# A change to a kernel

A Trainium2 kernel in raw Bass. Each change is traced through the code before it is run; then its result is given, and at the end why.

## The inputs

From the reference program:

~~~python
kernel_name = 'mk_conv_preact_d4_conv_nhwc192_r2_9f517b'
~~~

The reference program's inputs, by name, type and shape:

~~~text
x: float32 [4, 32, 32, 96]
L0_conv_in_proj_weight: float32 [384, 96]
L0_conv_out_proj_weight: float32 [96, 192]
L0_conv_x_proj_weight: float32 [4, 44, 192]
L0_conv_dt_projs_weight: float32 [4, 192, 12]
L0_conv_dt_projs_bias: float32 [4, 192]
L0_conv_A_logs: float32 [768, 16]
L0_conv_Ds: float32 [768]
L0_conv_out_norm_weight: float32 [192]
L0_conv_out_norm_bias: float32 [192]
L2_conv_in_proj_w: float32 [384, 96]
L2_conv_in_proj_b: float32 [384]
L2_conv_conv_w: float32 [192, 1, 3, 3]
L2_conv_conv_b: float32 [192]
L2_conv_x_proj_w: float32 [38, 192]
L2_conv_dt_proj_w: float32 [192, 6]
L2_conv_dt_proj_b: float32 [192]
L2_conv_A_log: float32 [192, 16]
L2_conv_Ds: float32 [192]
L2_conv_ln_g: float32 [192]
L2_conv_ln_b: float32 [192]
L2_conv_out_proj_w: float32 [96, 192]
L2_conv_out_proj_b: float32 [96]
L3_conv_in_proj_weight: float32 [384, 96]
L3_conv_out_proj_weight: float32 [96, 192]
L3_conv_x_proj_weight: float32 [4, 44, 192]
L3_conv_dt_projs_weight: float32 [4, 192, 12]
L3_conv_dt_projs_bias: float32 [4, 192]
L3_conv_A_logs: float32 [768, 16]
L3_conv_Ds: float32 [768]
L3_conv_out_norm_weight: float32 [192]
L3_conv_out_norm_bias: float32 [192]
~~~

## The kernel

This version passes the check below. Parts that the changes do not touch are left out, as marked.

~~~python
from contextlib import ExitStack, contextmanager
import concourse.bass as bass
from concourse import mybir
F32 = mybir.dt.float32
BF16 = mybir.dt.bfloat16
ALU = mybir.AluOpType
ACT = mybir.ActivationFunctionType
B, H, W, C = 4, 32, 32, 96
L = H * W
DI = 192
NS = 16
HALF = 512
BLK = 64
NBLK = DI // BLK
NP = NS // 2
RING = 3
ROUND = 12582912.0
GN_EPS = 1e-5
def halves():
    return [(i, slice(i * HALF, (i + 1) * HALF)) for i in range(L // HALF)]
@contextmanager
def cleared(nc):
    sems = []
    with ExitStack() as ctx:
        yield ctx, sems
    nc.clear_and_free_semaphores(sems)
    nc.all_engine_barrier()
def group_norm(nc, name, x_cm, g_cm, group_mean):
    with cleared(nc) as (ctx, sems):
        def sb(n, shape):
            return ctx.enter_context(nc.sbuf_tensor(f"{name}_{n}", shape, F32))
        def sem(n):
            sems.append(nc.alloc_semaphore(name=f"{name}_{n}"))
            return sems[-1]
# ... lines 35 to 43 left out
        ps = ctx.enter_context(nc.psum_tensor(f"{name}_ps", [C, 2, HALF], F32))
# ... lines 45 to 51 left out
            def chained(ins):
                done[0] += 1
                ins.then_inc(dve_step, 1)
                dve.wait_ge(dve_step, done[0])
# ... lines 56 to 76 left out
        def _(pe):
            pe.wait_ge(dve_step, n_stats)
            nc.tensor.matmul(ps[:, 0, 0:B], group_mean, mv[:, :, 0], start=True, stop=True).then_inc(means_ready, 1)
            pe.wait_ge(dve_step, n_stats + 4)
            nc.tensor.matmul(ps[:, 1, 0:B], group_mean, spread[:, :], start=True, stop=True).then_inc(vars_ready, 1)
        @block.scalar
        def _(act):
            act.preload_act_table_set("natural_log_exp_and_others")
            act.wait_ge(dve_step, n_stats + 5)
            nc.scalar.activation(logv[:, :], vare[:, :], ACT.Ln).then_inc(logs, 1)
            act.wait_ge(logs, 1)
            nc.scalar.activation(rstd[:, :], logv[:, :], ACT.Exp, scale=-0.5).then_inc(roots, 1)
def motif_layer(nc, x_cm, g_cm, ident, cols):
    with cleared(nc) as (ctx, sems):
        def sb(n, shape=(128, W, C)):
            return ctx.enter_context(nc.sbuf_tensor(f"motif_{n}", list(shape), F32))
        def sem(n):
            sems.append(nc.alloc_semaphore(name=f"motif_{n}"))
            return sems[-1]
        f, below, base, own, right, diag, cross, acc, val, rnd = (
            sb(n) for n in ("f", "below", "base", "own", "right", "diag", "cross", "acc", "val", "rnd"))
        ps = ctx.enter_context(nc.psum_tensor("motif_ps", [128, 8, HALF], F32))
# ... lines 99 to 123 left out
        def _(act):
            for k in range(banks_in):
                a, z = k * per_bank, min((k + 1) * per_bank, W)
                act.wait_ge(turned, k + 1)
                nc.scalar.copy(f[:, a:z, :], ps[:, k % 8, 0:(z - a) * C]).then_inc(f_ready, 1)
        @block.sync
        def _(sp):
            sp.wait_ge(below_ready, 1)
            sp.wait_ge(f_ready, banks_in)
            sp.dma_start(below[0:127, :, :], f[1:128, :, :]).then_inc(below_ready, 16)
        even, odd, mask = cols[:, 0:1], cols[:, 1:2], cols[:, 2:3]
        R, S = H - 2, C - 2
# ... lines 136 to 138 left out
            def chained(ins):
                done[0] += 1
                ins.then_inc(dve_step, 1)
                dve.wait_ge(dve_step, done[0])
            def floored(dst, a, b, rows, chans):
                d, v, r = (t[:, rows, chans] for t in (dst, val, rnd))
                chained(nc.vector.scalar_tensor_tensor(out=v, in0=a, scalar=0.5, in1=b, op0=ALU.mult, op1=ALU.mult))
                chained(nc.vector.tensor_scalar(r, v, ROUND, None, ALU.add))
                chained(nc.vector.tensor_scalar(r, r, ROUND, None, ALU.subtract))
                chained(nc.vector.tensor_tensor(v, r, v, ALU.is_gt))
                chained(nc.vector.tensor_tensor(d, r, v, ALU.subtract))
# ... lines 150 to 175 left out
    def __init__(self, keys):
        self.index = {k: i for i, (k, _) in enumerate(keys)}
        self.buf = dict(keys)
        self.nth, count = {}, [0, 0]
        for k, b in keys:
            self.nth[k] = count[b]
            count[b] += 1
        self.count, self.total = count, len(keys)
def scan_layer(nc, name, x_cm, g_cm, ident, cols_e, hbm, orders, dirs, rank, eps):
    assert orders == dirs == 1
    NJ = -(-dirs * NBLK // 2)
    NT = dirs * NP * NBLK
    RANKS = dirs * rank
    INJECT0 = NBLK + 1
    rows_of = [min(128, dirs * DI - 128 * j) for j in range(NJ)]
    with cleared(nc) as (ctx, sems):
        def sb(n, shape, dt=F32):
            return ctx.enter_context(nc.sbuf_tensor(f"{name}_{n}", shape, dt))
        def sem(n):
            sems.append(nc.alloc_semaphore(name=f"{name}_{n}"))
            return sems[-1]
# ... lines 197 to 211 left out
        pick = sb("pick", [128, 2 * NS, BLK], BF16)
# ... lines 213 to 230 left out
        bc = sb("bc", [128, dirs, L], BF16)
# ... lines 232 to 235 left out
        delta2 = sb("delta2", [128, dirs * NBLK, L])
        du2 = sb("du2", [128, dirs * NBLK, L])
        decay = sb("decay", [128, 2, L])
        inject = sb("inject", [128, 2, L])
        state = sb("state", [128, RING, L])
# ... lines 241 to 244 left out
        y_ps = ctx.enter_context(nc.psum_tensor(f"{name}_y_ps", [128, 3, HALF], F32))
        work0 = ctx.enter_context(nc.psum_tensor(f"{name}_work0", [128, L], F32))
        work1 = ctx.enter_context(nc.psum_tensor(f"{name}_work1", [128, L], F32))
        c_ps = ctx.enter_context(nc.psum_tensor(f"{name}_c_ps", [128, HALF], F32))
# ... lines 249 to 268 left out
        def wait_work(eng, b, key):
            eng.wait_ge(work_ready, b * uses.total + uses.index[key] + 1)
        def free_work(ins, key):
            ins.then_inc(work_free[uses.buf[key]], 1)
        def turn(b, o):
            return b * orders + o
# ... lines 275 to 294 left out
        def _(pe):
            pe.wait_ge(weights, 16 * len(loads))
            pe.wait_ge(set_up, n_setup)
            with pe.Fori(0, B) as b:
                def claim(key):
                    k = uses.buf[key]
                    pe.wait_ge(work_free[k], b * uses.count[k] + uses.nth[key] + 1)
                    return work[k]
                def product(key, rows, parts):
                    dst = claim(key)
                    for i, s in halves():
                        for n, (lhs, rhs) in enumerate(parts):
                            m = nc.tensor.matmul(dst[0:rows, s], lhs, rhs(i, s), start=(n == 0),
                                                 stop=(n == len(parts) - 1))
                    m.then_inc(work_ready, 1)
                def g_half(o):
                    img = g_cm[:, bass.ts(b, L)]
                    if o == 0:
                        return lambda i, s: img[:, s]
                    turned = img.rearrange("p (h w) -> p w h", w=W)
                    return lambda i, s: turned[:, i * (W // 2):(i + 1) * (W // 2), :]
                for o in range(orders):
# ... lines 317 to 342 left out
                    def spread_b(g, d, p):
                        G = it * dirs * NP + g
                        pe.wait_ge(bc_ready, it * dirs + d + 1)
                        pe.wait_ge(injected, (G - 1) * NBLK + INJECT0)
                        for i, s in halves():
                            m = nc.tensor.matmul(work[g % 2][:, s], pick[:, 2 * p:2 * p + 2, :], bc[:, d, s],
                                                 start=True, stop=True)
                        m.then_inc(b_ready, 1)
                    def spread_c(g, d, p):
                        G = it * dirs * NP + g
                        for i, s in halves():
                            pe.wait_ge(c_copied, G * 2 + i + 1)
                            nc.tensor.matmul(c_ps[:, :], pick[:, NS + 2 * p:NS + 2 * p + 2, :], bc[:, d, s],
                                             start=True, stop=True).then_inc(c_ready, 1)
                    def sum_states(t, c):
                        pe.wait_ge(multiplied, it * NT + t + 1 + RING + 1)
                        for i, s in halves():
                            src = read[:, t % RING, s]
                            if c < 2:
                                lhs = fold[:, BLK * (1 - c):BLK * (1 - c) + 128]
                                m = nc.tensor.matmul(y_ps[:, i, :], lhs, src, start=False, stop=(t == NT - 2))
                            else:
                                m = nc.tensor.matmul(y_ps[i * BLK:(i + 1) * BLK, 2, :], fold[:, BLK:2 * BLK], src,
                                                     start=False, stop=(t == NT - 1), skip_group_check=True)
                        m.then_inc(y_added, 1)
# ... lines 368 to 393 left out
        def _(act):
# ... lines 395 to 401 left out
            with act.Fori(0, B) as b:
                for o in range(orders):
# ... lines 404 to 456 left out
                    def copy_c(g):
                        G = it * dirs * NP + g
                        act.wait_ge(multiplied, G * NBLK + 1)
                        for i, s in halves():
                            act.wait_ge(c_ready, G * 2 + i + 1)
                            nc.scalar.copy(c_rows[:, g % 2, s], c_ps[:, :]).then_inc(c_copied, 1)
# ... lines 463 to 493 left out
        def _(pool):
            with pool.Fori(0, B) as b:
                for o in range(orders):
                    it = turn(b, o)
                    for t in range(NT):
                        g = t // NBLK
                        pool.wait_ge(scanned, it * NT + t + 1 + RING)
                        if t % NBLK == 0:
                            pool.wait_ge(c_copied, (it * dirs * NP + g) * 2 + 2 + 1)
                        pool.wait_ge(y_added, it * NT + t + 1)
                        nc.gpsimd.tensor_tensor(read[:, t % RING, :], state[:, t % RING, :], c_rows[:, g % 2, :],
                                                ALU.mult).then_inc(multiplied, 1)
        @block.vector
        def _(dve):
# ... lines 508 to 512 left out
            def setup(ins):
                n[0] += 1
                ins.then_inc(set_up, 1)
# ... lines 516 to 538 left out
            with dve.Fori(0, B) as b:
                for o in range(orders):
# ... lines 541 to 566 left out
                    for j in range(NJ):
# ... lines 568 to 578 left out
                        nc.vector.tensor_tensor(du[0:r, j, :], dl, u[0:r, j, :], ALU.mult).then_inc(sp_step, 1)
                    def inject_tile(t):
                        T, (d, p, c) = it * NT + t, tiles[t]
                        if p == 0 and c == 0:
                            dve.wait_ge(du2_in[d], (it + 1) * 16 * 2 * NBLK)
                        if c == 0:
                            dve.wait_ge(b_ready, it * dirs * NP + t // NBLK + 1)
                        dve.wait_ge(scanned, T - 1 + RING)
                        nc.vector.tensor_tensor(inject[:, t % 2, :], du2[:, d * NBLK + c, :], work[p % 2][:, :],
                                                ALU.mult).then_inc(injected, 1)
                    inject_tile(0)
                    for t, (d, p, c) in enumerate(tiles):
                        T = it * NT + t
                        if t + 1 < NT:
                            inject_tile(t + 1)
                        dve.wait_ge(injected, T + 1 + INJECT0)
                        dve.wait_ge(decay_ready, T + 1)
                        dve.wait_ge(multiplied, T + 2)
                        way = slice(None, None, 1 if d == 0 else -1)
                        nc.vector.tensor_tensor_scan(state[:, t % RING, way], decay[:, t % 2, way],
                                                     inject[:, t % 2, way], 0.0, ALU.mult, ALU.add).then_inc(scanned, 1)
                dve.wait_ge(y_out, 3 * orders * (b + 1))
                dve.sem_inc(y_summed, 1)
# ... lines 602 to 616 left out
                key = ("out", 0, 0)
                wait_work(dve, b, key)
                xs = x_cm[:, bass.ts(b, L)]
                nc.vector.scalar_tensor_tensor(out=xs, in0=work[uses.buf[key]][0:C, :], scalar=out_bias[:, 0:1],
                                               in1=xs, op0=ALU.add, op1=ALU.add).then_inc(x_added, 1)
                dve.wait_ge(x_added, b + 1)
                dve.sem_inc(work_free[uses.buf[key]], 1)
TURN_TILES = 2 * NP * NBLK
GROUPS = 2 * NP
DECAYS, STATES, READS = 2, 2, 3
LAG = 3
FINISH = {("z", 0): (1, 2), ("mean", 0): (4, 5), ("z", 1): (7, 8), ("var", 0): (10, 11), ("out", 0): (28, 29)}
PREPARE = [{("u", 0): (13, 14), ("u", 1): (16, 17), ("u", 2): (19, 20), ("bc", 0): (22, 23), ("bc", 1): (25, 26),
            ("dt", 0): (31, 32), ("dt", 1): (34, 35), ("dt", 2): (37, 38)},
           {("u", 0): (4, 5), ("u", 1): (7, 8), ("bc", 0): (10, 11), ("bc", 1): (16, 17), ("dt", 0): (19, 20),
            ("u", 2): (22, 23), ("dt", 1): (28, 29), ("dt", 2): (37, 38)}]
ACT_FINISH = {("square", 0): 10, ("square", 1): 11, ("silu", 0): 12, ("rstd", 0): 15, ("affine", 0): 18,
              ("affine", 1): 19}
ACT_PREPARE = [{("hi", 0): 27, ("mid", 0): 28, ("hi", 1): 30, ("mid", 1): 33, ("exp", 0): 36, ("one", 0): 36,
# ... lines 636 to 640 left out
DVE_FINISH = {("join", 0): 3, ("join", 1): 4, ("centre", 0): 8, ("centre", 1): 9, ("scale", 0): 16, ("scale", 1): 17,
              ("gate", 0): 20, ("gate", 1): 20, ("residual", 0): 34}
DVE_PREPARE = [{("rest", 0): 27, ("lo", 0): 29, ("rest", 1): 30, ("lo", 1): 33, ("fix", 0): 38, ("part", 0): 38,
# ... lines 644 to 648 left out
POOL_PREPARE = [{("delta", 0): 38, ("delta", 1): 41, ("delta", 2): 45},
                {("delta", 0): 36, ("delta", 1): 39, ("delta", 2): 45}]
FINISH_STEPS = {"square", "silu", "rstd", "affine", "join", "centre", "scale", "gate", "residual"}
def steps_at(t, turn, prepare, finish={}):
    table = {**(finish if turn.finish else {}), **prepare[turn.r]}
    return [key for key, at in table.items() if at == t]
def side_uses(r, finish):
    table = {**(FINISH if finish else {}), **PREPARE[r]}
    return sorted((t, key, i) for key, ts in table.items() for i, t in enumerate(ts))
class BankUses:
    def __init__(self):
        self.head = {(key, i): n for n, (_, key, i) in enumerate(side_uses(0, False))}
        self.n_head = len(self.head) + 2
        self.body = {}
        for first in (True, False):
            n, table = 0, {}
            for r in range(2):
                sides = side_uses(r, r == 0 and not first)
                for t in range(TURN_TILES):
                    if t % NBLK == 0:
                        for i in range(2):
                            table[r, "C", t // NBLK + 1, i] = n
                            n += 1
                    for at, key, i in sides:
                        if at == t:
                            table[r, key, i] = n
                            n += 1
            self.body[first] = (table, n)
    def base(self, b, first):
        if first:
            return self.n_head
        return b * self.body[False][1] + (self.n_head + self.body[True][1] - self.body[False][1])
def cross_scan_layer(nc, name, x_cm, g_cm, ident, cols_e, hbm, rank, eps):
    DIRS, NT, RANKS = 2, TURN_TILES, 32 + rank
    NJ = DIRS * NBLK // 2
    bank = BankUses()
    with cleared(nc) as (ctx, sems):
        def sb(n, shape, dt=F32):
            return ctx.enter_context(nc.sbuf_tensor(f"{name}_{n}", shape, dt))
        def sem(n):
            sems.append(nc.alloc_semaphore(name=f"{name}_{n}"))
            return sems[-1]
# ... lines 691 to 703 left out
        pick = sb("pick", [128, 2 * NS, BLK], BF16)
# ... lines 705 to 708 left out
                 (dt_bias, "dt_bias"), (a_neg, "a_logs"), (skip_w, "skip"), (norm_w, "norm"), (w_o_a, "w_o_a"), (w_o_b, "w_o_b")]
        u = sb("u", [128, NJ, L])
        bc = sb("bc", [128, 2, DIRS, L], BF16)
        t_e, t_l, t_r, t_w = (sb(n, [128, L]) for n in ("t_e", "t_l", "t_r", "t_w"))
        delta = sb("delta", [128, NJ, L])
        du_01 = sb("du_01", [128, NJ - 1, L])
        du = [du_01[:, 0, :], du_01[:, 1, :], u[:, NJ - 1, :]]
        delta2 = sb("delta2", [128, DIRS * NBLK, L])
        du2 = sb("du2", [128, DIRS * NBLK, L])
        decay = sb("decay", [128, DECAYS, L])
        state = sb("state", [128, STATES, L])
        inject = sb("inject", [128, 2, L])
        read = sb("read", [128, READS, L])
        c_rows = sb("c_rows", [128, 2, L])
        y_a = sb("y_a", [128, L])
        y_b_ranks = sb("y_b_ranks", [BLK + RANKS, L])
        y_b, ranks = y_b_ranks[0:BLK, :], y_b_ranks[BLK:BLK + RANKS, :]
        e_of = [t_e, t_r, t_e]
        raw_of = [t_w, t_l]
        y_ps = ctx.enter_context(nc.psum_tensor(f"{name}_y_ps", [128, 3, HALF], F32))
        b_ps = [ctx.enter_context(nc.psum_tensor(f"{name}_b_ps{k}", [128, L], F32)) for k in range(2)]
        side_ps = ctx.enter_context(nc.psum_tensor(f"{name}_side_ps", [128, HALF], F32))
        y_flat = y_ps[:, 0:2, :].rearrange("p a n -> p (a n)")
        (weights, set_up, consts, ranked, side_ready, side_free, bc_hi, bc_rest, bc_mid, bc_ready, sp_abs, sp_exp, sp_one,
         sp_log, sp_part, sp_delta, sp_du, decay_ready, scanned, injected, b_ready, multiplied, y_added, y_free, y_out,
         joined, centred, squared, logged, rooted, scaled, affine, silued, gated, x_added) = (
            sem(s) for s in (
                "weights", "set_up", "consts", "ranked", "side_ready", "side_free", "bc_hi", "bc_rest", "bc_mid", "bc_ready",
                "sp_abs", "sp_exp", "sp_one", "sp_log", "sp_part", "sp_delta", "sp_du", "decay_ready", "scanned", "injected",
                "b_ready", "multiplied", "y_added", "y_free", "y_out", "joined", "centred", "squared", "logged",
                "rooted", "scaled", "affine", "silued", "gated", "x_added"))
        delta2_in = [sem(f"delta2_in{d}") for d in range(DIRS)]
        du2_in = [sem(f"du2_in{d}") for d in range(DIRS)]
        PER_DIR = 16 * 2 * NBLK
        MULT0, SCAN0, SUM0, INJECT0 = STATES + 2, DECAYS, READS, NBLK + 1
        class Turn:
            def __init__(self, b, r, first):
                self.b, self.r, self.first = b, r, first
                self.number = b * 2 + r
                self.finish = r == 0 and not first
                self.table, self.base = bank.body[first][0], bank.base(b, first)
                self.next = self.number + 1
                self.next_image = b if r == 0 else ((b + 1) % B)
                self.next_order = 1 - r
                self.done_image = b - 1 if self.finish else None
            def use(self, *key):
                return self.table[(self.r, *key)] + self.base
        class Head:
            next, next_image, next_order, done_image, finish = 0, 0, 0, None, False
            def use(self, key, i):
                return bank.head[key, i]
        class Tail:
            done_image, finish = B - 1, True
            base = bank.base(B, False)
            def use(self, key, i):
                order = [(k, h) for _, k, h in side_uses(0, True) if k in FINISH]
                return self.base + order.index((key, i))
        def over_turns(eng, turn):
            for r in range(2):
                turn(Turn(0, r, True))
            with eng.Fori(1, B) as b:
                for r in range(2):
                    turn(Turn(b, r, False))
        def wait_side(eng, n):
            eng.wait_ge(side_free, n + 2)
# ... lines 774 to 777 left out
        def _(sp):
            for t, key in loads:
                sp.dma_start(t[tuple(slice(None) for _ in t.shape)], hbm[key]).then_inc(weights, 16)
            def copy_blocks(n, q):
                j, half = q // 2, q % 2
                rows = slice(half * BLK, half * BLK + BLK)
                sp.wait_ge(sp_delta, n * NJ + j + 1)
                sp.wait_ge(sp_du, n * NJ + j + 1)
                for side in range(2):
                    to = slice(side * BLK, side * BLK + BLK)
                    sp.dma_start(delta2[to, q, :], delta[rows, j, :]).then_inc(delta2_in[q // NBLK], 16)
                    sp.dma_start(du2[to, q, :], du[j][rows, :]).then_inc(du2_in[q // NBLK], 16)
            def copies(n, running):
                if running:
                    sp.wait_ge(y_added, n * NT - NT // 2 + SUM0)
                for q in range(NBLK):
                    copy_blocks(n, q)
                sp.wait_ge(y_added, n * NT + SUM0)
                for q in range(NBLK, 2 * NBLK):
                    copy_blocks(n, q)
# ... lines 798 to 803 left out
        def _(pe):
            pe.wait_ge(weights, 16 * len(loads))
            pe.wait_ge(set_up, n_setup)
            def g_half(image, order, i):
                img = g_cm[:, bass.ts(image, L)]
                if order == 0:
                    return img[:, i * HALF:(i + 1) * HALF]
                return img.rearrange("p (h w) -> p w h", w=W)[:, i * (W // 2):(i + 1) * (W // 2), :]
            def side(turn, key, i):
                kind, j = key
                n, s = turn.use(key, i), slice(i * HALF, (i + 1) * HALF)
                if kind == "u":
                    o = turn.next_order
                    rows, parts = 128, [(w_u[:, j * 128:(j + 1) * 128], g_half(turn.next_image, o, i))]
                elif kind == "bc":
                    k = turn.next_order * 2 + j
                    wait_side(pe, turn.use(("u", 1), 1))
                    rows, parts = 128, [(w_bc_a[:, k, :], u[:, 0, s]), (w_bc_b[:, k, :], u[0:BLK, 1, s])]
                elif kind == "dt":
                    pe.wait_ge(ranked, turn.next * 4 + 4)
                    rows, parts = 128, [(w_dt[:, turn.next_order, j * 128:(j + 1) * 128], ranks[:, s])]
                elif kind == "z":
                    rows, parts = 128, [(w_z[:, j * 128:(j + 1) * 128], g_half(turn.done_image, 0, i))]
                elif kind == "mean":
                    pe.wait_ge(joined, 2 * turn.done_image + 2)
                    rows, parts = 128, [(mean_w[:, :], y_a[:, s]), (mean_w[0:BLK, :], y_b[:, s])]
                elif kind == "var":
                    pe.wait_ge(squared, 2 * turn.done_image + 2)
                    rows, parts = 128, [(mean_w[:, :], t_e[:, s]), (mean_w[0:BLK, :], t_r[0:BLK, s])]
                else:
                    pe.wait_ge(gated, 2 * turn.done_image + 2)
                    rows, parts = C, [(w_o_a[:, :], y_a[:, s]), (w_o_b[:, :], y_b[:, s])]
                pe.wait_ge(side_free, n + 1)
                for k, (lhs, rhs) in enumerate(parts):
                    m = nc.tensor.matmul(side_ps[0:rows, :], lhs, rhs, start=(k == 0), stop=(k == len(parts) - 1))
                m.then_inc(side_ready, 1)
            def spread_b(number, order, g):
                d, p = g // NP, g % NP
                pe.wait_ge(bc_ready, number * 2 + d + 1)
                pe.wait_ge(injected, (number * GROUPS + g - 1) * NBLK + INJECT0)
                for i, s in halves():
                    m = nc.tensor.matmul(b_ps[g % 2][:, s], pick[:, 2 * p:2 * p + 2, :], bc[:, order, d, s],
                                         start=True, stop=True)
                m.then_inc(b_ready, 1)
            def spread_c(number, order, g, use):
                d, p = g // NP, g % NP
                pe.wait_ge(bc_ready, number * 2 + d + 1)
                for i, s in halves():
                    pe.wait_ge(side_free, use + i + 1)
                    nc.tensor.matmul(side_ps[:, :], pick[:, NS + 2 * p:NS + 2 * p + 2, :], bc[:, order, d, s],
                                     start=True, stop=True).then_inc(side_ready, 1)
            def turn_of(turn):
                o, number = turn.r, turn.number
                sides = side_uses(turn.r, turn.finish)
                for t, (d, p, c) in enumerate(tiles):
                    if c == 0:
                        def ahead(n):
                            g = t // NBLK + n
                            return (number, o, g) if g < GROUPS else (turn.next, turn.next_order, g - GROUPS)
                        spread_b(*ahead(2))
                        spread_c(*ahead(1), turn.use("C", t // NBLK + 1, 0))
                    for at, key, i in sides:
                        if at == t:
                            side(turn, key, i)
                    if t == 0:
                        pe.wait_ge(y_free, number + 1)
                    pe.wait_ge(multiplied, number * NT + t + 1 + MULT0)
                    for i, s in halves():
                        src = read[:, t % READS, s]
                        if c < 2:
                            lhs = fold[:, BLK * (1 - c):BLK * (1 - c) + 128]
                            m = nc.tensor.matmul(y_ps[:, i, :], lhs, src, start=(t == 0), stop=(t == NT - 2))
                        else:
                            m = nc.tensor.matmul(y_ps[i * BLK:(i + 1) * BLK, 2, :], fold[:, BLK:2 * BLK], src,
                                                 start=(t == 2), stop=(t == NT - 1), skip_group_check=True)
                    m.then_inc(y_added, 1)
                    if t == 3:
                        for i, s in halves():
                            nc.tensor.matmul(y_ps[:, i, :], skip_diag[:, o, 0, :], u[:, 0, s], start=False, stop=False)
                    if t == 6:
                        for i, s in halves():
                            nc.tensor.matmul(y_ps[i * BLK:(i + 1) * BLK, 2, :], skip_diag[0:BLK, o, 1, 0:BLK],
                                             u[0:BLK, 1, s], start=False, stop=False, skip_group_check=True)
            for _, key, i in side_uses(0, False):
                side(Head(), key, i)
            spread_b(0, 0, 0)
            spread_b(0, 0, 1)
            spread_c(0, 0, 0, bank.n_head - 2)
            over_turns(pe, turn_of)
            for _, key, i in side_uses(0, True):
                if key in FINISH:
                    side(Tail(), key, i)
        @block.scalar
        def _(act):
            act.preload_act_table_set("natural_log_exp_and_others")
            act.wait_ge(weights, 16 * len(loads))
            nc.scalar.activation(a_neg[:, :, :, :], a_neg[:, :, :, :], ACT.Exp).then_inc(consts, 1)
            act.wait_ge(consts, 1)
            nc.scalar.mul(a_neg[:, :, :, :], a_neg[:, :, :, :], -1.0).then_inc(consts, 1)
            act.wait_ge(consts, 2)
            act.wait_ge(set_up, n_setup)
            def take(turn, key, i):
# ... lines 906 to 908 left out
                if kind == "u":
                    if j == 2 and not isinstance(turn, Head):
                        act.wait_ge(du2_in[1], turn.next * PER_DIR)
                    ins = nc.scalar.copy(u[:, j, s], side_ps[:, :])
                elif kind == "bc":
# ... lines 914 to 917 left out
                elif kind == "dt":
                    bias = dt_bias[:, turn.next_order, j:j + 1]
                    if not isinstance(turn, Head):
                        for d in range(DIRS):
                            act.wait_ge(delta2_in[d], turn.next * PER_DIR)
                        act.wait_ge(sp_delta, turn.next * NJ)
                        act.wait_ge(sp_du, turn.next * NJ)
                    if j == 1 and turn.finish:
                        act.wait_ge(x_added, turn.done_image + 1)
                    if j == 2:
                        act.wait_ge(sp_delta, turn.next * NJ + 1)
                    nc.scalar.activation(e_of[j][:, s], side_ps[:, :], ACT.Abs, bias=bias).then_inc(sp_abs, 1)
                    ins = nc.scalar.activation(delta[:, j, s], side_ps[:, :], ACT.Relu, bias=bias)
# ... lines 931 to 938 left out
                else:
                    if not isinstance(turn, Tail):
                        act.wait_ge(sp_delta, turn.next * NJ)
                    ins = nc.scalar.copy(t_r[0:C, s], side_ps[0:C, :])
                ins.then_inc(side_free, 1)
            def step(turn, kind, j):
                if kind in FINISH_STEPS:
                    done = turn.done_image
                if kind == "square":
                    act.wait_ge(centred, 2 * done + 2)
                    if j == 0:
                        nc.scalar.activation(t_e[:, :], y_a[:, :], ACT.Square).then_inc(squared, 1)
                    else:
                        nc.scalar.activation(t_r[0:BLK, :], y_b[:, :], ACT.Square).then_inc(squared, 1)
                elif kind == "silu":
                    wait_side(act, turn.use(("z", 1), 1))
                    nc.scalar.activation(t_w[:, :], t_w[:, :], ACT.Silu).then_inc(silued, 1)
                    nc.scalar.activation(t_l[0:BLK, :], t_l[0:BLK, :], ACT.Silu).then_inc(silued, 1)
                    act.preload_act_table_set("natural_log_exp_and_others")
                elif kind == "rstd":
                    wait_side(act, turn.use(("var", 0), 1))
                    nc.scalar.activation(t_e[:, :], t_e[:, :], ACT.Exp, scale=-0.5).then_inc(rooted, 1)
                elif kind == "affine":
                    act.wait_ge(scaled, 2 * done + 2)
                    y, r = ((y_a, 128), (y_b, BLK))[j]
                    nc.scalar.activation(y[:, :], y[:, :], ACT.Identity, bias=norm_w[0:r, 1, j:j + 1],
                                         scale=norm_w[0:r, 0, j:j + 1]).then_inc(affine, 1)
                elif kind == "hi":
                    wait_side(act, turn.use(("bc", j), 1))
                    nc.scalar.copy(bc[:, turn.next_order, j, :], raw_of[j][:, :]).then_inc(bc_hi, 1)
                elif kind == "mid":
                    act.wait_ge(bc_rest, turn.next * 2 + j + 1)
                    nc.scalar.copy(bc[BLK:128, turn.next_order, j, :], raw_of[j][BLK:128, :]).then_inc(bc_mid, 1)
                elif kind == "exp":
                    act.wait_ge(sp_abs, (turn.next * NJ + j) * 2 + 2)
                    nc.scalar.activation(e_of[j][:, :], e_of[j][:, :], ACT.Exp, scale=-1.0).then_inc(sp_exp, 1)
                elif kind == "one":
                    n = turn.next * NJ + j
                    act.wait_ge(sp_exp, n + 1)
                    act.wait_ge(bc_ready, turn.next * 2 + 2)
                    if j > 0:
                        act.wait_ge(sp_part, n * 2)
                    nc.scalar.activation(t_w[:, :], e_of[j][:, :], ACT.Identity, bias=1.0).then_inc(sp_one, 1)
                else:
                    act.wait_ge(sp_one, turn.next * NJ + j + 1)
                    nc.scalar.activation(t_l[:, :], t_w[:, :], ACT.Ln).then_inc(sp_log, 1)
            def take_y(number, order):
                act.wait_ge(y_added, (number + 1) * NT + SUM0)
                to_a, to_b = (y_a, y_b) if order == 0 else (t_e, t_l)
                if order == 1:
                    act.wait_ge(sp_delta, (number + 2) * NJ)
                    act.wait_ge(sp_part, (number + 2) * 2 * NJ)
                nc.scalar.copy(to_a[:, :], y_flat).then_inc(y_out, 1)
                for i, s in halves():
                    nc.scalar.copy(to_b[0:BLK, s], y_ps[i * BLK:(i + 1) * BLK, 2, :]).then_inc(y_out, 1)
                act.wait_ge(y_out, 3 * (number + 1))
                act.sem_inc(y_free, 1)
            def copy_c(G, slot, use):
                act.wait_ge(multiplied, (G - 1) * NBLK + MULT0)
                for i, s in halves():
                    act.wait_ge(side_ready, use + i + 1)
                    nc.scalar.copy(c_rows[:, slot, s], side_ps[:, :]).then_inc(side_free, 1)
            def turn_of(turn):
                o, number = turn.r, turn.number
                sides = side_uses(turn.r, turn.finish)
                for t, (d, p, c) in enumerate(tiles):
                    if p == 0 and c == 0:
                        act.wait_ge(delta2_in[d], (number + 1) * PER_DIR)
                    act.wait_ge(scanned, number * NT + t - DECAYS + 1 + SCAN0)
                    nc.scalar.activation(decay[:, t % DECAYS, :], delta2[:, d * NBLK + c, :], ACT.Exp,
                                         scale=a_neg[:, o * 2 + d, c, p:p + 1]).then_inc(decay_ready, 1)
                    for at, key, i in sides:
                        if at == t - LAG:
                            take(turn, key, i)
                    if c == 0:
                        g = t // NBLK
                        if g > 0:
                            use = turn.use("C", g, 0)
                        else:
                            use = turn.base - 2 if o == 0 else bank.body[turn.first][0][0, "C", GROUPS, 0] + turn.base
                        copy_c(number * GROUPS + g, g % 2, use)
                    if t == 2 and not (turn.first and o == 0):
                        take_y(number - 1, 1 - o)
                    for kind, j in steps_at(t, turn, ACT_PREPARE, ACT_FINISH):
                        step(turn, kind, j)
# ... lines 1024 to 1048 left out
        def _(pool):
            def step(turn, kind, j):
                pool.wait_ge(sp_part, (turn.next * NJ + j) * 2 + 2)
                nc.gpsimd.tensor_tensor(delta[:, j, :], delta[:, j, :], e_of[j][:, :], ALU.subtract).then_inc(sp_delta, 1)
            def turn_of(turn):
                number = turn.number
                for t in range(NT):
                    g = t // NBLK
                    pool.wait_ge(scanned, number * NT + t + 1 + SCAN0)
                    if t % NBLK == 0:
                        if g > 0:
                            use = turn.use("C", g, 1)
                        else:
                            use = turn.base - 1 if turn.r == 0 else (
                                bank.body[turn.first][0][0, "C", GROUPS, 1] + turn.base)
                        wait_side(pool, use)
                    pool.wait_ge(y_added, number * NT + t - READS + 1 + SUM0)
                    nc.gpsimd.tensor_tensor(read[:, t % READS, :], state[:, t % STATES, :], c_rows[:, g % 2, :],
                                            ALU.mult).then_inc(multiplied, 1)
                    for kind, j in steps_at(t, turn, POOL_PREPARE):
                        step(turn, kind, j)
# ... lines 1070 to 1073 left out
        def _(dve):
# ... lines 1075 to 1079 left out
            def setup(ins):
                n[0] += 1
                ins.then_inc(set_up, 1)
# ... lines 1083 to 1099 left out
            assert n[0] == n_setup
            def step(turn, kind, j):
                if kind in FINISH_STEPS:
                    done = turn.done_image
                    y, t_of, r = ((y_a, (t_e, t_r, t_w), 128), (y_b, (t_l, t_r, t_l), BLK))[j]
                if kind == "join":
                    dve.wait_ge(y_out, 6 * done + 6)
                    dst = y[:, :].rearrange("p (h w) -> p w h", w=W)
                    nc.vector.tensor_tensor(dst, dst, t_of[0][0:r, :].rearrange("p (w h) -> p w h", h=H),
                                            ALU.add).then_inc(joined, 1)
                elif kind == "centre":
                    wait_side(dve, turn.use(("mean", 0), 1))
                    nc.vector.tensor_tensor(y[:, :], y[:, :], t_r[0:r, :], ALU.subtract).then_inc(centred, 1)
                elif kind == "scale":
                    dve.wait_ge(rooted, done + 1)
                    nc.vector.tensor_tensor(y[:, :], y[:, :], t_e[0:r, :], ALU.mult).then_inc(scaled, 1)
                elif kind == "gate":
                    dve.wait_ge(affine, 2 * done + 2)
                    dve.wait_ge(silued, 2 * done + 2)
                    nc.vector.tensor_tensor(y[:, :], y[:, :], t_of[2][0:r, :], ALU.mult).then_inc(gated, 1)
                elif kind == "residual":
                    wait_side(dve, turn.use(("out", 0), 1))
                    xs = x_cm[:, bass.ts(done, L)]
                    nc.vector.tensor_tensor(xs, xs, t_r[0:C, :], ALU.add).then_inc(x_added, 1)
                elif kind == "rest":
                    dve.wait_ge(bc_hi, turn.next * 2 + j + 1)
                    raw = raw_of[j][BLK:128, :]
                    nc.vector.tensor_tensor(raw, raw, bc[BLK:128, turn.next_order, j, :],
                                            ALU.subtract).then_inc(bc_rest, 1)
                elif kind == "lo":
                    dve.wait_ge(bc_mid, turn.next * 2 + j + 1)
                    low = bc[96:128, turn.next_order, j, :]
                    nc.vector.tensor_tensor(low, raw_of[j][96:128, :], low, ALU.subtract).then_inc(bc_ready, 1)
                elif kind == "fix":
                    dve.wait_ge(sp_log, turn.next * NJ + j + 1)
                    nc.vector.scalar_tensor_tensor(out=t_w[:, :], in0=t_w[:, :], scalar=1.0, in1=t_l[:, :],
                                                   op0=ALU.subtract, op1=ALU.subtract).then_inc(sp_part, 1)
                elif kind == "du":
                    if not isinstance(turn, Head):
                        for d in range(DIRS):
                            dve.wait_ge(du2_in[d], turn.next * PER_DIR)
                    dve.wait_ge(sp_delta, turn.next * NJ + j + 1)
                    nc.vector.tensor_tensor(du[j], delta[:, j, :], u[:, j, :], ALU.mult).then_inc(sp_du, 1)
                else:
                    dve.wait_ge(sp_part, (turn.next * NJ + j) * 2 + 1)
                    nc.vector.scalar_tensor_tensor(out=e_of[j][:, :], in0=t_w[:, :], scalar=0.0, in1=e_of[j][:, :],
                                                   op0=ALU.max, op1=ALU.subtract).then_inc(sp_part, 1)
            def inject_tile(number, t):
                T, (d, p, c) = number * NT + t, tiles[t]
                if p == 0 and c == 0:
                    dve.wait_ge(du2_in[d], (number + 1) * PER_DIR)
                if c == 0:
                    dve.wait_ge(b_ready, number * GROUPS + t // NBLK + 1)
                dve.wait_ge(scanned, T - 1 + SCAN0)
                nc.vector.tensor_tensor(inject[:, t % 2, :], du2[:, d * NBLK + c, :], b_ps[p % 2][:, :],
                                        ALU.mult).then_inc(injected, 1)
            def turn_of(turn):
                number = turn.number
                for t, (d, p, c) in enumerate(tiles):
                    T = number * NT + t
                    inject_tile(number + (t + 1) // NT, (t + 1) % NT)
                    dve.wait_ge(injected, T + 1 + INJECT0)
                    dve.wait_ge(decay_ready, T + 1)
                    dve.wait_ge(multiplied, T - STATES + 1 + MULT0)
                    way = slice(None, None, 1 if d == 0 else -1)
                    nc.vector.tensor_tensor_scan(state[:, t % STATES, way], decay[:, t % DECAYS, way],
                                                 inject[:, t % 2, way], 0.0, ALU.mult, ALU.add).then_inc(scanned, 1)
                    for kind, j in steps_at(t, turn, DVE_PREPARE, DVE_FINISH):
                        step(turn, kind, j)
            for j in range(DIRS):
                step(Head(), "rest", j)
                step(Head(), "lo", j)
            for j in range(NJ):
                step(Head(), "fix", j)
                step(Head(), "part", j)
            for j in range(NJ):
                step(Head(), "du", j)
            inject_tile(0, 0)
            over_turns(dve, turn_of)
            for kind in ("join", "centre", "scale", "gate"):
                for j in range(2):
                    step(Tail(), kind, j)
            step(Tail(), "residual", 0)
def network(nc, hbm, out):
    with ExitStack() as ctx:
        def sb(n, shape):
            return ctx.enter_context(nc.sbuf_tensor(n, shape, F32))
# ... lines 1187 to 1192 left out
        loaded = ctx.enter_context(nc.semaphore("loaded"))
        stored = ctx.enter_context(nc.semaphore("stored"))
        with nc.Block() as block:
            @block.sync
            def _(sp):
                sp.dma_start(x_cm[:, :], hbm["x"]).then_inc(loaded, 16)
                sp.dma_start(ident[:, :], hbm["ident"]).then_inc(loaded, 16)
                sp.dma_start(group_mean[:, :], hbm["group_mean"]).then_inc(loaded, 16)
                sp.dma_start(state_cols[:, :], hbm["state_cols"]).then_inc(loaded, 16)
                sp.dma_start(row_cols[:, :], hbm["row_cols"]).then_inc(loaded, 16)
                sp.wait_ge(loaded, 5 * 16)
        def ssm(n, orders, dirs, rank, conv, eps):
            weights = {k[3:]: v for k, v in hbm.items() if k.startswith(n + "_")}
            group_norm(nc, f"{n}_gn", x_cm[:, :], g_cm[:, :], group_mean[:, :])
            if conv:
                scan_layer(nc, n, x_cm, g_cm, ident[:, :], state_cols, weights, orders, dirs, rank, eps)
            else:
                cross_scan_layer(nc, n, x_cm, g_cm, ident[:, :], state_cols, weights, rank, eps)
# ... lines 1211 to 1217 left out
            def _(sp):
                sp.dma_start(out, x_cm[:, :]).then_inc(stored, 16)
                sp.wait_ge(stored, 16)
def _ssm_arrays(np, n, in_w, out_w, xp, dtw, dtb, a_logs, ds, norm_w, norm_b, orders, dirs):
# ... lines 1222 to 1225 left out
    def tiles(v):
        r = np.zeros((256,), np.float32)
        r[:DI] = v
        return r.reshape(2, 128).T
    wt = in_w.T
    r = {"w_u": np.concatenate([wt[:, :DI], wt[:, :DI]], 1), "w_z": np.concatenate([wt[:, DI:], wt[:, DI:DI + BLK]], 1)}
    bc = np.stack([np.tile(xp[k, rank:].T, (1, 4)) for k in flat], 1)
# ... lines 1233 to 1254 left out
def kernel(**inputs):
# ... lines 1256 to 1283 left out
    hbm = {k[3:]: nc.dram_tensor(k, a.shape, mybir.dt.from_np(a.dtype), kind="ExternalInput").ap()
           for k, a in arrays.items()}
    out = nc.dram_tensor("out_y", [C, B * L], F32, kind="ExternalOutput").ap()
# ... lines 1287 to 1290 left out
~~~

## The check

Each version is built for the chip and then run in the instruction-level simulator with its race detector on. The run must end, and the outputs must be finite and agree with the reference within bounds. A version can fail by a data race, a semaphore race, a deadlock, NaN or inf, wrong values, a read of memory that it has not written, or a refusal by the build. The simulator fills memory that was never written with NaN and refuses most reads of bytes that still belong to an earlier tile. The race detector takes semaphore waits and drains, with what follows from them, as order. Queue order serves between TensorE's matmuls and transposes, except in the row-tile case below; on another engine it does not order a compute instruction's write after an earlier compute instruction's read, whatever the distance. It also counts as data races, when nothing orders them, two engines on one PSUM bank and 32-partition quadrant, reads included; two matmuls from different row tiles of one tiling mode into one bank and quadrant; and two Pool instructions in which different Q7 cores both read or both write the same 16 partitions, the cores being counted from each operand's start partition. A wait on an engine's compute instruction covers its earlier compute instructions. Most reads of SBUF or PSUM bytes last written under another tensor's name are refused, padding included.

## Change 1, to the kernel above

~~~diff
--- before.py
+++ after.py
@@ -623,7 +623,7 @@
                 dve.sem_inc(work_free[uses.buf[key]], 1)
 TURN_TILES = 2 * NP * NBLK
 GROUPS = 2 * NP
-DECAYS, STATES, READS = 2, 2, 3
+SCAN0, STATES, READS = 2, 2, 3
 LAG = 3
 FINISH = {("z", 0): (1, 2), ("mean", 0): (4, 5), ("z", 1): (7, 8), ("var", 0): (10, 11), ("out", 0): (28, 29)}
 PREPARE = [{("u", 0): (13, 14), ("u", 1): (16, 17), ("u", 2): (19, 20), ("bc", 0): (22, 23), ("bc", 1): (25, 26),
@@ -715,7 +715,6 @@
         du = [du_01[:, 0, :], du_01[:, 1, :], u[:, NJ - 1, :]]
         delta2 = sb("delta2", [128, DIRS * NBLK, L])
         du2 = sb("du2", [128, DIRS * NBLK, L])
-        decay = sb("decay", [128, DECAYS, L])
         state = sb("state", [128, STATES, L])
         inject = sb("inject", [128, 2, L])
         read = sb("read", [128, READS, L])
@@ -726,7 +725,8 @@
         e_of = [t_e, t_r, t_e]
         raw_of = [t_w, t_l]
         y_ps = ctx.enter_context(nc.psum_tensor(f"{name}_y_ps", [128, 3, HALF], F32))
-        b_ps = [ctx.enter_context(nc.psum_tensor(f"{name}_b_ps{k}", [128, L], F32)) for k in range(2)]
+        b_ps = ctx.enter_context(nc.psum_tensor(f"{name}_b_ps", [128, L], F32))
+        decay_ps = ctx.enter_context(nc.psum_tensor(f"{name}_decay_ps", [128, L], F32))
         side_ps = ctx.enter_context(nc.psum_tensor(f"{name}_side_ps", [128, HALF], F32))
         y_flat = y_ps[:, 0:2, :].rearrange("p a n -> p (a n)")
         (weights, set_up, consts, ranked, side_ready, side_free, bc_hi, bc_rest, bc_mid, bc_ready, sp_abs, sp_exp, sp_one,
@@ -740,7 +740,7 @@
         delta2_in = [sem(f"delta2_in{d}") for d in range(DIRS)]
         du2_in = [sem(f"du2_in{d}") for d in range(DIRS)]
         PER_DIR = 16 * 2 * NBLK
-        MULT0, SCAN0, SUM0, INJECT0 = STATES + 2, DECAYS, READS, NBLK + 1
+        MULT0, SUM0, INJECT0 = STATES + 2, READS, NBLK + 1
         class Turn:
             def __init__(self, b, r, first):
                 self.b, self.r, self.first = b, r, first
@@ -840,9 +840,9 @@
             def spread_b(number, order, g):
                 d, p = g // NP, g % NP
                 pe.wait_ge(bc_ready, number * 2 + d + 1)
-                pe.wait_ge(injected, (number * GROUPS + g - 1) * NBLK + INJECT0)
+                pe.wait_ge(injected, (number * GROUPS + g) * NBLK + INJECT0)
                 for i, s in halves():
-                    m = nc.tensor.matmul(b_ps[g % 2][:, s], pick[:, 2 * p:2 * p + 2, :], bc[:, order, d, s],
+                    m = nc.tensor.matmul(b_ps[:, s], pick[:, 2 * p:2 * p + 2, :], bc[:, order, d, s],
                                          start=True, stop=True)
                 m.then_inc(b_ready, 1)
             def spread_c(number, order, g, use):
@@ -856,12 +856,12 @@
                 o, number = turn.r, turn.number
                 sides = side_uses(turn.r, turn.finish)
                 for t, (d, p, c) in enumerate(tiles):
+                    g = t // NBLK + 1
+                    ahead = (number, o, g) if g < GROUPS else (turn.next, turn.next_order, 0)
                     if c == 0:
-                        def ahead(n):
-                            g = t // NBLK + n
-                            return (number, o, g) if g < GROUPS else (turn.next, turn.next_order, g - GROUPS)
-                        spread_b(*ahead(2))
-                        spread_c(*ahead(1), turn.use("C", t // NBLK + 1, 0))
+                        spread_c(*ahead, turn.use("C", g, 0))
+                    if c == 1:
+                        spread_b(*ahead)
                     for at, key, i in sides:
                         if at == t:
                             side(turn, key, i)
@@ -887,7 +887,6 @@
             for _, key, i in side_uses(0, False):
                 side(Head(), key, i)
             spread_b(0, 0, 0)
-            spread_b(0, 0, 1)
             spread_c(0, 0, 0, bank.n_head - 2)
             over_turns(pe, turn_of)
             for _, key, i in side_uses(0, True):
@@ -1004,8 +1003,8 @@
                 for t, (d, p, c) in enumerate(tiles):
                     if p == 0 and c == 0:
                         act.wait_ge(delta2_in[d], (number + 1) * PER_DIR)
-                    act.wait_ge(scanned, number * NT + t - DECAYS + 1 + SCAN0)
-                    nc.scalar.activation(decay[:, t % DECAYS, :], delta2[:, d * NBLK + c, :], ACT.Exp,
+                    act.wait_ge(scanned, number * NT + t + SCAN0)
+                    nc.scalar.activation(decay_ps[:, :], delta2[:, d * NBLK + c, :], ACT.Exp,
                                          scale=a_neg[:, o * 2 + d, c, p:p + 1]).then_inc(decay_ready, 1)
                     for at, key, i in sides:
                         if at == t - LAG:
@@ -1151,7 +1150,7 @@
                 if c == 0:
                     dve.wait_ge(b_ready, number * GROUPS + t // NBLK + 1)
                 dve.wait_ge(scanned, T - 1 + SCAN0)
-                nc.vector.tensor_tensor(inject[:, t % 2, :], du2[:, d * NBLK + c, :], b_ps[p % 2][:, :],
+                nc.vector.tensor_tensor(inject[:, t % 2, :], du2[:, d * NBLK + c, :], b_ps[:, :],
                                         ALU.mult).then_inc(injected, 1)
             def turn_of(turn):
                 number = turn.number
@@ -1162,7 +1161,7 @@
                     dve.wait_ge(decay_ready, T + 1)
                     dve.wait_ge(multiplied, T - STATES + 1 + MULT0)
                     way = slice(None, None, 1 if d == 0 else -1)
-                    nc.vector.tensor_tensor_scan(state[:, t % STATES, way], decay[:, t % DECAYS, way],
+                    nc.vector.tensor_tensor_scan(state[:, t % STATES, way], decay_ps[:, way],
                                                  inject[:, t % 2, way], 0.0, ALU.mult, ALU.add).then_inc(scanned, 1)
                     for kind, j in steps_at(t, turn, DVE_PREPARE, DVE_FINISH):
                         step(turn, kind, j)
~~~

### Trace

1. Hunks in order.
 - Module constants: `DECAYS` goes and `SCAN0 = 2` becomes global.
 - SBUF tensor `decay` is removed.
 - PSUM: two `b_ps` of [128, 1024] become one, and `decay_ps` [128, 1024] is new.
 - The local tuple loses `SCAN0`.
 - `spread_b` waits `injected` with g instead of g - 1 and writes the single `b_ps`.
 - PE `turn_of`: `spread_c` of group g+1 stays at c == 0; `spread_b` now runs for g+1 at c == 1, formerly g+2 at c == 0.
 - The prologue `spread_b(0, 0, 1)` is dropped.
 - ACT: the `scanned` wait rises by one and the output is `decay_ps`.
 - DVE: inject reads `b_ps` and scan reads `decay_ps`.

2. Constants. NBLK = 192/64 = 3, NP = 8, NT = 48, GROUPS = 16. SCAN0 was DECAYS = 2 and stays 2; MULT0 = 4, SUM0 = 3, INJECT0 = 4. The initial increments are in unprinted lines, but the unchanged scan wait `injected, T + 1 + INJECT0` fits a start of 4, and the unchanged inject wait `scanned, T - 1 + SCAN0` fits a start of 2. Printed uses of `DECAYS` are all replaced.

3. PSUM space. y_ps 3 banks, b_ps 2, decay_ps 2, side_ps 1: eight banks of eight, as 3+2+2+1 was before. Each tensor is a whole number of 2 KiB banks, so none shares a bank. SBUF shrinks by 8 KiB per partition.

4. Operand legality. ACT may write PSUM in a 4-byte dtype; `decay_ps` is fp32. Inject takes du2 (SBUF) and b_ps (PSUM). Scan takes decay_ps (PSUM) and inject (SBUF). The Trainium skill's PSUM page allows a VectorE instruction one PSUM tensor input, and each has one. Each matmul writes 512 columns, one bank. The reversed `way` is a step of -1 inside the row, dim 0 untouched. No Pool or DMA operand is moved to PSUM: the Pool multiply reads state and c_rows. This closes.

5. Is decay_ps overwritten while scan T-1 reads it? ACT for tile T waits `number * NT + t + SCAN0` = T+2, so T scans are complete, the last being T-1. T=0 needs 2, the initial value; T=1 needs 3, scan 0; T=24 needs 26, scan 23; T=47 needs 49, scan 46. Scan T waits `decay_ready, T + 1`. Write and read strictly alternate, so neither a byte race nor an ACT/DVE bank conflict can occur. All 1024 columns are written before the first read.

6. Is b_ps overwritten while inject reads it? For G = number*16+g the wait is 3G+4, meaning 3G injects complete, the last being tile 3G-1, the final one of group G-1. G=0 needs 4, initial; G=1 needs 7, injects 0 to 2; G=16 needs 52, inject 47. The reader waits `b_ready` G+1 at c == 0, and c = 1, 2 follow on the same engine behind that wait. Spreads: one in the prologue plus 16 per turn, so the inject at t=47 for the next turn needs 16(number+1)+1, exactly the count reached at t=46. PE against DVE on these banks is ordered both ways.

7. Does the later spread cause a deadlock in steady state? PE at t=3g+1 waits for inject 3g+2. DVE issues `inject_tile` for 3g+2 in its turn 3g+1; it needs scan 3g, which PE's previous tile already required through `multiplied`. Between them stand DVE's steps of tile 3g. After the spread, inject 3g+3 in DVE turn 3g+2 finds b_ready g+2 (counting group g+1 as index g+1). For g=0: spread_b(1) at PE tile 1 waits count 7, inject 2; inject 3 then waits b_ready 2. No cycle.

8. Turn boundary: PE at t=0 waits `y_free, number + 1`, which ACT gives in `take_y` at t == 2. ACT tile 2 now needs scan 1, formerly scan 0. Scan 1 needs inject 1, decay 1 and the multiply of the previous turn's tile 47; inject 2 ahead of it needs scan 0 and b_ready of group 0, spread at the previous t=46. None needs PE tile 0. `take_y` needs the sums of the previous turn, already past. Then y_free releases PE, tile 1 spreads group 1, and inject 3 proceeds. DVE is at turn 2 meanwhile, and its join is only at 3. This closes narrowly but fully.

9. Does the tighter ACT wait trap a DVE step? A DVE step at t follows scan t, so ACT can reach tile t+1 but no longer t+2. Printed pairs: join 3 after take_y 2; centre 8 needs mean half 1, PE 5, taken at 8; scale 16 after rstd 15; gate 20 after affine 19; residual 34 after out taken at 32; rest 27/30 with hi 27/30; lo 29/33 with mid 28/33. None needs t+2. Some r=0 entries and the r=1 tables of ACT_PREPARE and DVE_PREPARE are left out, so that part stays open. In reverse, ACT steps waiting on DVE steps of the same t have decay t already issued.

10. Side-bank numbering: `BankUses` counts C uses at t % 3 == 0, then sides. `spread_c` is still at c == 0 before sides, with g = t//3+1 as its use. `spread_b` uses no side slot, so the order is intact. `ahead` at t=45 and 46 is (turn.next, turn.next_order, 0), matching the old wrap.

11. Which orders went with the old `spread_b` at c == 0? It waited for the same injected count one tile sooner. No side falls at t=3g, and at c == 1 `spread_b` still stands before the sides. They write only side_ps under `side_free`, and read g_cm, which the layer does not write, and u[:,0], u[:,1], ranks, y_a, y_b, t_e, t_r under their own waits: `wait_side`, `ranked`, `joined`, `squared`, `gated`. ACT takes rely on `scanned`, which is now stronger.

12. bc reuse: ACT's `hi` rewrites bc[next_order] after `wait_side` for the bc matmul of the current turn, at PE 23 or 11. The previous turn's last own-order read, spread_b(15) at t=43, precedes that matmul on PE, whose matmuls complete in program order. `spread_b` of a next turn's group 0 waits bc_ready itself. Closed.

13. Forecast. No fault was found. The riskiest new access is the single `decay_ps` written by ACT under a DVE reader; `act.wait_ge(scanned, number * NT + t + SCAN0)` with `decay_ready` closes it. The remaining doubt is in the unprinted step tables and initial increments. The version is expected to pass.

Verdict before the run: it passes the check (chance of passing: 88 in 100).

### Result

The version deadlocked.

~~~text
DeadlockException: Deadlock detected!
simulate(): machine quiescent with 8 timeline(s) still parked — deadlock:
  Core 0: DVE waits for PE, PE waits for ACT, ACT waits for DVE.
  The program has branches, so an instruction said to be still to come may never run.
  Core 0: DVE is stuck at I-5673 (EventSemaphore, just before kernel.py:1153): L0_b_ready (Sem122) is 1 and must be >= 2. PE I-487 (Matmult, kernel.py:845) would add 1, but comes 6 instructions after I-479, where PE is stuck; 63 more instructions would add to it.
  Core 0: PE is stuck at I-479 (Matmult, kernel.py:853): L0_side_free (Sem107) is 19 and must be >= 20. ACT I-2682 (TensorCopy, kernel.py:999) would add 1, but comes 2 instructions after I-2679, where ACT is stuck; 211 more instructions would add to it.
  Core 0: ACT is stuck at I-2679 (Activation, kernel.py:1007): L0_scanned (Sem120) is 4 and must be >= 5. DVE I-5678 (TensorScalarPtr, kernel.py:1164) would add 1, but comes 3 instructions after I-5673, where DVE is stuck; 189 more instructions would add to it.
  Core 0: PL is stuck at I-4592 (EventSemaphore, just before kernel.py:1065): L0_scanned (Sem120) is 4 and must be >= 5. DVE I-5678 (TensorScalarPtr, kernel.py:1164) would add 1, but comes 3 instructions after I-5673, where DVE is stuck; 189 more instructions would add to it.
  Core 0: SP is stuck at I-221 (EventSemaphore, just before kernel.py:788): L0_y_added (Sem124) is 3 and must be >= 27. PE I-483 (Matmult, kernel.py:875) would add 1, but comes 3 instructions 
~~~

## Trying a fix

DVE, before `inject_tile(3)`, has `b_ready` 1 and needs 2. PE is in tile 0's `spread_c` of group 1 with `side_free` 19 of 20: its second half needs ACT's copy of the first, which `copy_c` makes at t = 3. ACT has `scanned` 4 of 5, since decay 3 now waits 3 + SCAN0, which is scan 2. DVE issues `inject_tile(3)` before scan 2, and `spread_b` of group 1 stands behind `spread_c`, at c == 1. The later spread and the stronger decay wait close the cycle. The single `decay_ps` needs that wait, so `spread_b` has to precede `spread_c` at c == 0. Its wait, inject 3g+2, needs scan 3g, group g and DVE's steps of tile 3g. Every group repeats the pattern through the same lines. The message is cut within SP's entry.

~~~diff
--- before.py
+++ after.py
@@ -860,7 +860,6 @@
                     ahead = (number, o, g) if g < GROUPS else (turn.next, turn.next_order, 0)
                     if c == 0:
+                        spread_b(*ahead)
                         spread_c(*ahead, turn.use("C", g, 0))
-                    if c == 1:
-                        spread_b(*ahead)
                     for at, key, i in sides:
                         if at == t:
~~~

PE at tile 3g waits for inject 3g+2, which needs scan 3g and the multiply of tile 3g-2, both independent of the sum of tile 3g. Group g+1 is then spread before `spread_c` can block, so scan 3g+2 and ACT's copy at tile 3g+3 follow. The count of spreads, one plus sixteen per turn, and the side slots are unchanged. The remaining risk is a left-out step table that needs ACT two tiles ahead. Chance of passing: 90 in 100.

The patched version passed the check.

The run confirms that the patch cures the deadlock; the patched version was not run on a chip. The single `b_ps` and `decay_ps` stay. It gives up `spread_b` at c == 1, and `spread_c` now queues behind the wait for inject 3g+2. In the cause, "has to precede" is too strong: the cycle also rests on DVE issuing the inject of tile t+1 before scan t, and on `copy_c` following the decay of its tile on ACT, so a change to either order could break it too.

## Why change 1 failed

The rule that decides the case is in the code: each engine's stream meets its waits in program order, so a producer that stands behind a blocked wait cannot supply the event that would release that wait. A chip would hang too; the Trainium skill's page on debugging hangs names unsatisfiable semaphore waits as a cause.

Before the change, group 1 was spread in the prologue and each later group two groups ahead. Decay 3 also needed scan 1, not scan 2.

The trace in hindsight. Step 7 failed. It took `b_ready` 2 as reachable and ended "No cycle", following only the `injected` wait inside `spread_b`. It never asked what PE must pass to reach tile 1. Step 8 repeated this with "tile 1 spreads group 1, and inject 3 proceeds", and "closes narrowly but fully" is false. Step 10 checked the numbering of the C uses but not who frees half 0 before half 1. Step 9 compared ACT steps with DVE steps and left out the chain through PE. Step 13 carried the error into its forecast and placed the remaining doubt in unprinted lines, while the fault lay in printed ones.

The printed lines suffice: `pe.wait_ge(side_free, use + i + 1)` stands before `spread_b` in PE's order; `copy_c(number * GROUPS + g, g % 2, use)` follows the decay of its tile; `inject_tile(number + (t + 1) // NT, (t + 1) % NT)` precedes the scan of tile t. The start value of `side_free` is unprinted, but `wait_side` with n + 2 beside `side_free, n + 1` implies 1. The byte-ordering findings of steps 5 and 6 agree with a recount, and the patched version keeps their waits.

To carry over. When a producer moves later in its queue or a wait is made stronger, as when a double buffer is cut to one, follow everything that the producer's queue must pass before it, including frees given by a third engine behind its own waits. Check it against work the consumer issues one tile ahead.
